# A change to a kernel

A Trainium2 kernel in raw Bass. Each change is traced through the code before it is run; then its result is given, and at the end why.

## The inputs

From the reference program:

~~~python
kernel_name = 'mk_perceiver_d1_seqx_r2_9a9650'
~~~

The reference program's inputs, by name, type and shape:

~~~text
x: float32 [16, 64, 512]
ctx_768: float32 [16, 1601, 384]
L0_xattn_ln1_g: float32 [512]
L0_xattn_ln1_b: float32 [512]
L0_xattn_ln2_g: float32 [384]
L0_xattn_ln2_b: float32 [384]
L0_xattn_Wq: float32 [512, 512]
L0_xattn_bq: float32 [512]
L0_xattn_Wk: float32 [384, 512]
L0_xattn_bk: float32 [512]
L0_xattn_Wv: float32 [384, 512]
L0_xattn_bv: float32 [512]
L0_xattn_Wo: float32 [512, 512]
L0_xattn_bo: float32 [512]
L0_attn_Wq: float32 [512, 512]
L0_attn_bq: float32 [512]
L0_attn_Wk: float32 [512, 512]
L0_attn_bk: float32 [512]
L0_attn_Wv: float32 [512, 512]
L0_attn_bv: float32 [512]
L0_attn_Wo: float32 [512, 512]
L0_attn_bo: float32 [512]
L0_attn_rel_emb: float32 [1023, 32]
L0_ffn_W1: float32 [2048, 512]
L0_ffn_b1: float32 [2048]
L0_ffn_W2: float32 [512, 2048]
L0_ffn_b2: float32 [512]
~~~

## The kernel

This version passes the check below. Parts that the changes do not touch are left out, as marked.

~~~python
from contextlib import ExitStack
import concourse.bass as bass
from concourse import mybir
F32 = mybir.dt.float32
F16 = mybir.dt.float16
BF16 = mybir.dt.bfloat16
ALU = mybir.AluOpType
ACT = mybir.ActivationFunctionType
AX = mybir.AxisListType
P = 128
def build_program(nc, A, out):
    B, L, D = A["x"].shape
    _, S, DC = A["ctx_768"].shape
    E = A["L0_xattn_Wq"].shape[1]
    ROWS = B * L
    NT = ROWS // P
    KD, KC, KE = D // P, DC // P, E // P
# ... lines 18 to 26 left out
    ctx = ExitStack()
    with ctx:
        def sb(name, shape, dt=F32):
            return ctx.enter_context(nc.sbuf_tensor(name, shape, dt))
# ... lines 31 to 37 stand in the diff
        ident_f = sb("ident_f", [P, P])
        ident_h = sb("ident_h", [P, P], F16)
        ones_h = sb("ones_h", [P, P], F16)
        minus_half = sb("minus_half", [P, 16])
        x_sb = sb("x_sb", [P, NT, D])
        VEC = {}
        rows = 0
        for key, n in (("xattn_ln1_g", KD), ("xattn_ln1_b", KD), ("xattn_bq", KE), ("xattn_bk", KE),
                       ("xattn_ln2_g", KC), ("xattn_ln2_b", KC), ("xattn_bv", KE), ("attn_bq", KD),
                       ("attn_bk", KD), ("ffn_b1", A["L0_ffn_b1"].shape[0] // P)):
# ... lines 48 to 64 left out
        area = sb("area", [P, AREA // 4])
        def carve(at, shape, dt=F32):
            size = 1
            for n in shape[1:]:
                size *= n
            size *= mybir.dt.size(dt)
            assert at % 4 == 0 and at + size <= AREA, (at, size)
            v = area[0:shape[0], at // 4:(at + size + 3) // 4]
            v = v if dt == F32 else v.bitcast(dt)
            if len(shape) > 2:
                letters = "abcde"[:len(shape) - 1]
                v = v.rearrange(f"p ({' '.join(letters)}) -> p {' '.join(letters)}", **{l: n for l, n in zip(letters[1:], shape[2:])})
            return v, at + (size + 3) // 4 * 4
        at = 0
        wq, at = carve(at, [P, KD, E])
        wk, at = carve(at, [P, KC, E])
        wqT, at = carve(at, [P, KE, D])
        wkT, at = carve(at, [P, KE, DC + 1])
        wqk, at = carve(at, [P, KD, DC + 1])
        xwo, _ = carve(0, [P, KE, D])
# ... lines 85 to 88 left out
        xwvo, at = carve(at, [P, KC, D])
        ln_st, ln_at = carve(at, [P, NT, 6])
        ln_mv, ln_at = carve(ln_at, [P, NT, 2])
        ln_ve, ln_at = carve(ln_at, [P, NT])
        ln_r, ln_at = carve(ln_at, [P, NT])
        abv, _ = carve(at, [P, D])
        xvo_bias, at = carve(at, [P, D])
        a_f, _ = carve(at, [P, KC + 1, 512])
        F = A["L0_ffn_b1"].shape[0]
        KF = F // P
        H = D // A["L0_attn_rel_emb"].shape[1]
        DH = D // H
        HC = P // DH
        HP = H // 2
        REL = 2 * L
# ... lines 104 to 110 stand in the diff
        small, at = carve(at, [P, 64])
        DENSE_BIG = at
        WPIECE = 4 * F // 4
# ... lines 114 to 120 left out
        a_all, at = carve(at, [P, B, NPART * KC + 1, L], BF16)
        raw = pair([P, NJ, DC])
        y, _ = carve(at - NJ * DC * 4, [P, NT, D])
# ... lines 124 to 137 left out
        mxa, at = carve(at, [P, L])
        mxb, at = carve(at, [P, L])
        mx, at = carve(at, [P, P])
        mq, at = carve(at, [L, 1])
        mbc, at = carve(at, [P, L])
        rz, at = carve(at, [P, L])
        at = 0
        awq, at = carve(at, [P, KD, D])
        awk, at = carve(at, [P, KD, D])
        awv, at = carve(at, [P, KD, D])
        awo, at = carve(at, [P, KD, D])
        assert at <= DENSE_KEPT
        at = DENSE_BIG
        w1T, at = carve(at, [P, KD, F], F16)
        w2T, at = carve(at, [P, KF, D], F16)
        c2T, at = carve(at, [P, KC, P])
# ... lines 154 to 161 stand in the diff
        early_wraw = [carve(at + i * WPIECE * 4, [P, WPIECE])[0] for i in range(2)]
        ssb, at = carve(at, [P, H, L])
        psb, at = carve(at, [P, H, L])
        ptT, at = carve(at, [P, HP, P])
        ctxT, at = carve(at, [P, KD, P])
        zn, at = carve(at, [P, D])
        zh, at = carve(at, [P, KD, P], F16)
        zl, at = carve(at, [P, KD, P], F16)
        wneg, _ = carve(at, [P, WPIECE], F16)
        wter = [carve(at + (i + 1) * WPIECE * 2, [P, WPIECE], F16)[0] for i in range(3)]
        gf, at = carve(at, [P, KF, P])
        gh, at = carve(at, [P, KF, P], F16)
        gl, at = carve(at, [P, KF, P], F16)
        xb2, at = carve(at, [P, D])
        ot, at = carve(at, [P, D])
        xc, at = carve(at, [P, D])
        zc, at = carve(at, [P, D])
# ... lines 179 to 184 left out
        STAT1, MV1, VE1, RS1, STAT2, MV2, VE2, RS2 = 0, 6, 8, 9, 10, 16, 18, 19
        WSUM, WSCALE, WTHR, WNTHR, BMAX, FS, FINV, BEXP = 20, 28, 30, 32, 39, 40, 41, 42
# ... lines 187 to 192 stand in the diff
                    "wk_loaded xvo_loaded").split()
        names += ("ln_stat ln_aggr ln_var ln_rstd ln_done xT_ready yT_out").split()
# ... lines 195 to 199 left out
        names += ("dense_loaded rows_loaded abv_loaded zeros_done anti_ready small_ps b1_step b1_max_step "
                    "small_step small_done wsum_done wthr_ready neg_done ternary_done turned_w_ps turned_w_taken "
# ... lines 202 to 204 left out
        names += ("q_ps q_taken k_ps k_taken v_ps v_taken relative_ps relative_taken skew_stored skew_loaded").split()
        names += ("att_scores_ps clip_done radd_done rowmax_done rowsub_done rowexp_done rowsum_done row_scale_step "
                    "probs_ready probs_turned probs_taken values_ps values_taken att_out_ps att_out_taken ln2_stats "
# ... lines 208 to 240 left out
        def w_piece(i):
            if i < NW // 2:
                return A["L0_ffn_W1"].rearrange("(c p) e -> p c e", p=P)[:, 4 * i:4 * i + 4, :]
            return A["L0_ffn_W2"].rearrange("(c p) e -> p c e", p=P)[:, i - 4:i - 3, :]
# ... lines 245 to 254 left out
        def at_least(eng, semaphore, value):
            if not (isinstance(value, int) and value <= 0):
                eng.wait_ge(semaphore, value)
        def wait_alone(eng, semaphore, value):
            eng.wait_ge(s["ident_ready"], 1)
            eng.wait_ge(semaphore, value)
        out_rows = out.rearrange("b l d -> (b l) d")
        def rows(t):
            return slice(t * P, (t + 1) * P) if isinstance(t, int) else bass.ds(t * P, P)
        def tile(t):
            return x_sb[:, t, :] if isinstance(t, int) else x_sb[:, bass.ds(t, 1), :].squeeze(1)
        def run_dense(eng, step):
# ... lines 267 to 273 stand in the diff
            step(NT + 1, False, False, True)
        block = ctx.enter_context(nc.Block())
        @block.sync
        def _(sp):
            sp.dma_start(wk[:, :, :], A["L0_xattn_Wk"].rearrange("(c p) e -> p c e", p=P)).then_inc(s["wk_loaded"], 16)
            sp.dma_start(wq[:, :, :], A["L0_xattn_Wq"].rearrange("(c p) e -> p c e", p=P)).then_inc(s["wq_loaded"], 16)
            for key, (r, n) in VEC.items():
                sp.dma_start(vec_rows[r:r + n, :], A["L0_" + key].rearrange("(c p) -> c p", p=P)).then_inc(s["vec_loaded"], 16)
            for t in range(NT):
                sp.dma_start(x_sb[:, t, :], A["x"].rearrange("b l d -> (b l) d")[t * P:(t + 1) * P, :]).then_inc(x_loaded[t // (NT // 2)], 16)
            def load_group(n, u, g):
# ... lines 285 to 287 left out
                sp.dma_start(raw[u][:, js[0]:js[-1] + 1, :], full[:, js[0]:js[-1] + 1, :]).then_inc(raw_loaded[u][g], 16)
                if g == NG - 1:
                    tail = ctx_in[n, FT * P:S, :] if isinstance(n, int) else ctx_in[bass.ds(n, 1), FT * P:S, :].squeeze(0)
                    sp.dma_start(raw[u][0:TAIL, FT, :], tail).then_inc(raw_loaded[u][g], 16)
            for g in range(NG):
                load_group(0, 0, g)
            sp.wait_ge(s["query_weights_ps"], 2 * KE + KD + 4)
            sp.dma_start(xwv, A["L0_xattn_Wv"].rearrange("(c p) e -> p c e", p=P)).then_inc(s["xvo_loaded"], 16)
            sp.dma_start(xwo, A["L0_xattn_Wo"].rearrange("(c p) e -> p c e", p=P)).then_inc(s["xvo_loaded"], 16)
            sp.wait_ge(s["xT_ready"], NT)
# ... lines 298 to 302 left out
            sp.wait_ge(s["folded_part"], NAF)
            load_a(0, 0)
            load_a(1, 1)
            def load_next(k, u, between=None):
                for g in range(NG):
                    wait_alone(sp, s["lo_ready"], NJ * 2 * k + NJ * u + GROUPS[g][-1] + 1)
# ... lines 309 to 311 left out
                wait_alone(sp, s["score_done"], NJ * 2 * k + NJ * (u + 1))
                load_a(2 * k + 2 + u, u)
            def load_for_sum(i):
                if i >= 4:
                    sp.wait_ge(s["wsum_done"], i - 3)
                src = w_piece(i)
                sp.dma_start(wsum_raw[:, i % 4, :].rearrange("p (c e) -> p c e", c=src.shape[1]), src).then_inc(wsum_loaded[i % 4], 16)
            load_next(0, 0)
            load_next(0, 1)
            sp.wait_ge(s["folded_part"], 2 * NAF)
            sp.wait_ge(s["xvo_ps"], XVO_ROW + 1)
# ... lines 323 to 325 left out
            for h in range(HC):
                sp.dma_start(rel_rows[:, h, :], A["L0_attn_rel_emb"][first_rel:first_rel + REL, :]).then_inc(s["rows_loaded"], 16)
            for dst, key in ((xbo, "xattn_bo"), (abo, "attn_bo"), (fb2, "ffn_b2")):
                sp.dma_start(dst, A["L0_" + key].partition_broadcast(P)).then_inc(s["rows_loaded"], 16)
# ... lines 330 to 335 left out
            sp.wait_ge(s["wsum_done"], NW)
            for dst, key in ((awq, "attn_Wq"), (awk, "attn_Wk"), (awv, "attn_Wv"), (awo, "attn_Wo")):
                sp.dma_start(dst, A["L0_" + key].rearrange("(c p) e -> p c e", p=P)).then_inc(s["dense_loaded"], 16)
            with sp.Fori(2, B // 2 - 1) as k:
                load_next(k, 0)
                load_next(k, 1)
            sp.wait_ge(s["context_ready"], B)
            def load_w(i):
                if i in W_BEFORE:
                    sp.wait_ge(s["ternary_done"], W_BEFORE[i] + 1)
                src = w_piece(i)
                sp.dma_start(wraw[W_BUF[i]].rearrange("p (c e) -> p c e", c=src.shape[1]), src).then_inc(wraw_loaded[W_BUF[i]], 16)
# ... lines 348 to 359 stand in the diff
                for v in range(2):
                    src = bass.AP(tensor=skew.tensor, offset=v * L * H * REL + L - 1, ap=[[H * REL - 1, L], [REL, H], [1, L]])
                    sp.dma_start(rsk[v * L:(v + 1) * L, :, :], src).then_inc(s["skew_loaded"], 16)
            def store(t):
                wait_alone(sp, s["out_ready"], t + 1)
                sp.dma_start(out_rows[rows(t), :], ot).then_inc(s["stored"], 16)
# ... lines 366 to 374 left out
            run_dense(sp, dense)
            sp.wait_ge(s["stored"], 16 * NT)
        @block.gpsimd
        def _(pool):
# ... lines 379 to 388 left out
            for i in range(4):
                sl = slice(NT // 2 * (i % 2), NT // 2 * (i % 2 + 1))
                pool.wait_ge(s["ln_var"], i + 1)
                pool.tensor_tensor(ln_r[:, sl], ln_ve[:, sl], minus_half[:, 0:NT // 2], ALU.pow).then_inc(s["ln_rstd"], 1)
# ... lines 393 to 423 left out
            with pool.Fori(1, B // 2 - 1) as k:
# ... lines 425 to 436 left out
            pool.wait_ge(s["rows_loaded"], 16 * (HC + 3))
            pool.tensor_tensor(xbo, xbo, xvo_bias, ALU.add).then_inc(s["x_biased"], 1)
            pool.wait_ge(s["x_biased"], 1)
            def with_bias(ts):
# ... lines 441 to 448 stand in the diff
                if isinstance(t, int) and t == 0:
                    with_bias(range(1, NT))
                if att:
                    pw(VE2, RS2, t - 1, "ln2_var", "ln2_rstd")
                    pool.wait_ge(s["att_out_taken"], t)
                    at_least(pool, s["out_ready"], t - 1)
                    pool.tensor_tensor(xb2, zc, fb2, ALU.add).then_inc(s["residual2_ready"], 1)
            run_dense(pool, dense)
        @block.scalar
        def _(act):
            act.wait_ge(s["ident_ready"], 1)
            act.copy(ident_h[:, :], ident_f[:, :]).then_inc(s["ident_ready"], 1)
            act.copy(ones_h[:, :], ones_f[:, :]).then_inc(s["ident_ready"], 1)
            act.wait_ge(s["vec_ready"], 2)
            for e in range(KE):
                act.wait_ge(s["query_weights_ps"], e + 1)
                act.copy(wkT[:, e, 0:DC], tb[e][:, 0:DC]).then_inc(s["query_weights_out"], 1)
            for e in range(KE):
                act.wait_ge(s["query_weights_ps"], KE + e + 1)
                act.copy(wqT[:, e, :], tb[e]).then_inc(s["query_weights_out"], 1)
            act.wait_ge(s["query_weights_ps"], 2 * KE + 2)
            for e in range(KE):
                act.activation(wkT[:, e, DC:DC + 1], u_ps[:, e:e + 1], ACT.Identity, bias=col("xattn_bk", e), scale=1.0).then_inc(s["query_weights_out"], 1)
            act.wait_ge(s["query_weights_ps"], 2 * KE + 2)
            for e in range(KE):
                act.activation(t_vec[:, e:e + 1], u_ps[:, KE + e:KE + e + 1], ACT.Identity, bias=col("xattn_bq", e), scale=1.0).then_inc(s["query_weights_out"], 1)
            for c in range(KD):
                act.wait_ge(s["query_weights_ps"], 2 * KE + 3 + c)
                act.activation(wqk[:, c, :], tb[c][:, 0:DC + 1], ACT.Identity, bias=0.0, scale=col("xattn_ln1_g", c)).then_inc(s["query_weights_out"], 1)
            act.wait_ge(s["query_weights_ps"], 2 * KE + KD + 4)
            act.copy(u_const[:, :], u_ps[:, 8:8 + KC]).then_inc(s["query_weights_out"], 1)
            act.copy(c_const[:, :], u_ps[:, 16:17]).then_inc(s["query_weights_out"], 1)
            def rows_out(h):
                for t in range(NT // 2 * h, NT // 2 * (h + 1)):
                    act.wait_ge(s["xT_ready"], t + 1)
                    act.copy(yT_all[:, :, t * P:(t + 1) * P], xb3[t % 3][:, :].rearrange("p (c r) -> p c r", c=KD)).then_inc(s["yT_out"], 1)
            def parts_out(h, part, cs=range(KC + 1)):
                HB = 512 // L
                for c in cs:
                    act.wait_ge(s["folded_f32"], NAF * h + (KC + 1) * part + c + 1)
                    if c < KC:
                        dst = a_all[:, h * HB:(h + 1) * HB, KC * part + c, :]
                        act.copy(dst, a_f[:, c, :].rearrange("p (b l) -> p b l", l=L)).then_inc(s["folded_part"], 1)
# ... lines 492 to 495 left out
            def xvo_out(i, src):
                act.wait_ge(s["xvo_ps"], i + 1)
                if i == 0:
                    for e in range(KE):
                        act.activation(sv_vec[:, e:e + 1], src[:, e:e + 1], ACT.Identity, bias=col("xattn_bv", e), scale=1.0).then_inc(s["xvo_taken"], 1)
                elif i <= XVO_TURNED:
                    act.copy(wvT[:, i - 1, :], src[:, 0:DC]).then_inc(s["xvo_taken"], 1)
                elif i < XVO_ROW:
                    m = i - XVO_TURNED - 1
                    act.activation(xwvo[:, m, :], src[:, :], ACT.Identity, bias=0.0, scale=col("xattn_ln2_g", m)).then_inc(s["xvo_taken"], 1)
                else:
                    act.copy(xvo_bias, src[:, :]).then_inc(s["xvo_taken"], 1)
# ... lines 508 to 515 left out
            def norm(k, u, j):
# ... lines 517 to 519 left out
                act.activation(raw[u][0:m, j, :], raw[u][0:m, j, :], ACT.Identity, bias=nb[u][0:m, j:j + 1],
                               scale=rs[u][0:m, j:j + 1]).then_inc(s["key_normed"], 1)
            def high_part(k, u, j):
# ... lines 523 to 526 left out
                act.copy(xh[u][0:m, j, :], raw[u][0:m, j, :]).then_inc(s["hi_ready"], 1)
            def exps(k, u):
                n = 2 * k + u
                act.wait_ge(s["sub_done"], n + 1)
                act.activation(pf[u][:, :, :], pf[u][:, :, :], ACT.Exp, bias=0.0, scale=1.0).then_inc(s["exp_done"], 1)
            def p_high(k, u):
                n = 2 * k + u
                act.wait_ge(s["exp_done"], n + 1)
                act.copy(ph[u][:, :, :], pf[u][:, :, :]).then_inc(s["ph_ready"], 1)
# ... lines 536 to 565 left out
            with act.Fori(2, B // 2 - 1) as k:
# ... lines 567 to 572 left out
            def gelus(t, f4s):
                for f4 in f4s:
                    act.wait_ge(s["hidden_ps"], 4 * t + f4 + 1)
                    if f4 % 2 == 0:
                        at_least(act, s["gelu_low_ready%d" % (f4 // 2)], t)
                    for f in range(4):
                        act.activation(gf[:, 4 * f4 + f, :], FBANK[f4][:, f * P:(f + 1) * P], ACT.Gelu, bias=col("ffn_b1", 4 * f4 + f),
                                       scale=1.0).then_inc(s["gelu_done"], 1)
            def row_exp(t):
                act.wait_ge(s["rowsub_done"], t + 1)
                act.activation(psb, ssb, ACT.Exp, bias=0.0, scale=1.0).then_inc(s["rowexp_done"], 1)
# ... lines 584 to 590 stand in the diff
                at_least(act, s["v_ps"], t)
                act.copy(yT.rearrange("p a b -> p (a b)"), ws[:, :]).then_inc(s["yT_taken"], 1)
            def q_out(t):
                act.wait_ge(s["q_ps"], t + 1)
                for m in range(KD):
# ... lines 596 to 615 stand in the diff
                act.copy(zh.rearrange("p a b -> p (a b)"), ww[:, :]).then_inc(s["z_high_ready"], 1)
            def turned_out(t, place):
                if not isinstance(t, int) or t > 1:
                    return
                for g in TURN_AT[t].get(place, []):
                    act.wait_ge(s["turned_w_ps"], g + 1)
                    i, half = g // 2, g % 2
                    src = u_ps[:, :].bitcast(F16)
                    if i < NW // 2:
                        act.copy(w1T[:, 2 * half:2 * half + 2, 4 * i * P:4 * (i + 1) * P], src.rearrange("p (o f) -> p o f", o=2)).then_inc(s["turned_w_taken"], 1)
                    else:
                        act.copy(w2T[:, 8 * half:8 * half + 8, (i - 4) * P:(i - 3) * P], src.rearrange("p (f o) -> p f o", f=8)).then_inc(s["turned_w_taken"], 1)
            def dense(t, proj, att, ffn):
# ... lines 629 to 639 left out
                    row_exp(t - 1)
                if proj:
                    q_out(t)
# ... lines 643 to 649 stand in the diff
                for place in ("att_turn", "values", "att_values", "att_o"):
                    turned_out(t, place)
            run_dense(act, dense)
        @block.tensor
        def _(pe):
# ... lines 655 to 688 left out
            def turn_rows(h):
                for t in range(NT // 2 * h, NT // 2 * (h + 1)):
                    pe.wait_ge(s["ln_done"], NT + t + 1)
# ... lines 692 to 695 left out
            def fold(h, m, dst):
                if m == 0:
                    pe.wait_ge(s["yT_out"], NT // 2 * (h + 1))
# ... lines 699 to 732 left out
            pe.wait_ge(s["yT_out"], NT)
# ... lines 734 to 822 left out
            def small_sums():
                pe.wait_ge(s["anti_ready"], 1)
                pe.wait_ge(s["rows_loaded"], 16 * (HC + 3))
                pe.matmul(wr[:, 0:REL], rel_rows.rearrange("r h d -> r (h d)"), anti_f[:, :], start=True, stop=True).then_inc(s["small_ps"], 1)
                pe.wait_ge(s["wsum_done"], NW)
                pe.matmul(ww[:, 0:NW], ones_f[:, :], sm(WSUM, NW), start=True, stop=True).then_inc(s["small_ps"], 1)
                pe.wait_ge(s["b1_step"], 1)
                pe.transpose(gbank[0][0:1, 0:P], sm(BMAX), ident_f[:, :]).then_inc(s["small_ps"], 1)
                pe.wait_ge(s["b1_step"], 2)
                pe.matmul(gbank[1][:, 0:2], ones_f[0:1, :], small[0:1, 44:46], start=True, stop=True).then_inc(s["small_ps"], 1)
            def turn_w(t, place):
                if not isinstance(t, int) or t > 1:
                    return
                for g in TURN_AT[t].get(place, []):
                    i, half = g // 2, g % 2
                    pe.wait_ge(s["ternary_done"], i + 1)
                    at_least(pe, s["turned_w_taken"], g)
                    for b in range(8):
                        at = (b % 4) * D + (2 * half + b // 4) * P if i < NW // 2 else (8 * half + b) * P
                        ins = pe.transpose(u_ps[:, b * P // 2:(b + 1) * P // 2].bitcast(F16), wter[i % 3][:, at:at + P], ident_h[:, :])
                    ins.then_inc(s["turned_w_ps"], 1)
            def xattn_o(t):
                pe.wait_ge(s["context_tile_ready"], t + 1)
                at_least(pe, s["att_out_taken"], t - 1)
                for c in range(KC):
# ... lines 848 to 860 stand in the diff
                    if f4 == 0:
                        pe.wait_ge(s["z_low_ready"], t + 1)
# ... lines 863 to 870 left out
            def att_turn(t):
                pe.wait_ge(s["probs_ready"], t + 1)
                for i in range(2):
                    for q in range(4):
                        hp = 4 * i + q
                        ins = pe.transpose(gbank[i][:, q * P:(q + 1) * P], psb[:, 2 * hp:2 * hp + 2, :].rearrange("p a b -> p (a b)"), ident_f[:, :])
# ... lines 877 to 882 left out
            def ffn_out(t, quarters):
                half = quarters[0] // 2
                pe.wait_ge(s["gelu_low_ready%d" % half], t + 1)
                if quarters[0] == 0:
                    at_least(pe, s["out_ready"], t)
                for f in range(KF // 4 * quarters[0], KF // 4 * (quarters[-1] + 1)):
                    for g in (gh, gl):
                        ins = pe.matmul(u_ps[:, :], g[:, f, :], w2T[:, f, :], start=(f == 0 and g is gh), stop=(f == KF - 1 and g is gl))
                if quarters[-1] == 3:
# ... lines 892 to 904 stand in the diff
                    pe.wait_ge(s["gelu_done"], KF * (t - 2) + (12 if w is awq else 16))
                for m in range(KD):
                    for c in range(KD):
# ... lines 908 to 928 stand in the diff
                for c in range(KD):
                    ins = pe.transpose(ww[:, c * P:(c + 1) * P], zn[:, c * P:(c + 1) * P], ident_f[:, :])
                ins.then_inc(s["z_turned"], 1)
            def dense(t, proj, att, ffn):
# ... lines 933 to 950 left out
                if ffn:
                    ffn_in(t - 2, [3])
# ... lines 953 to 959 stand in the diff
                    turn_w(t, "k")
                if ffn:
# ... lines 962 to 964 left out
                if proj:
                    relative(t)
# ... lines 967 to 973 stand in the diff
                    values(t)
                turn_w(t, "values")
# ... lines 976 to 987 left out
        def _(dve):
# ... lines 989 to 1000 left out
            def variances(k, u, g):
# ... lines 1002 to 1005 left out
                dve.tensor_scalar(ve[u][:, sl], mv[u][:, sl, 1], EPS, None, ALU.add).then_inc(s["var_ready"], 1)
# ... lines 1007 to 1018 left out
            def row_stats(i, h):
                src = (x_sb, y)[i]
                half = range(NT // 2 * h, NT // 2 * (h + 1))
                for t in half:
                    if i == 0:
                        dve.wait_ge(x_loaded[h], 16 * (NT // 2))
                    else:
                        dve.wait_ge(s["ln_done"], t + 1)
                    dve.bn_stats(ln_st[:, t, :], src[:, t, :]).then_inc(s["ln_stat"], 1)
                for t in half:
                    dve.wait_ge(s["ln_stat"], NT * i + t + 1)
                    dve.bn_aggr(ln_mv[:, t, :], ln_st[:, t, :]).then_inc(s["ln_aggr"], 1)
                dve.wait_ge(s["ln_aggr"], NT * i + half[-1] + 1)
                dve.tensor_scalar(ln_ve[:, half[0]:half[-1] + 1], ln_mv[:, half[0]:half[-1] + 1, 1], EPS, None, ALU.add).then_inc(s["ln_var"], 1)
            def row_norm(i, h):
                src = (x_sb, y)[i]
# ... lines 1035 to 1080 left out
            def max_rest(k, u):
# ... lines 1082 to 1085 left out
                dve.tensor_tensor(mxb[0:TAIL, :], mxb[0:TAIL, :], scores_ps[u][0:TAIL, FT * L:NJ * L], ALU.max).then_inc(s["max_tail"], 1)
# ... lines 1087 to 1097 left out
            def subtract_max(k, u):
# ... lines 1099 to 1101 left out
                dve.tensor_tensor(pf[u][:, :, :], scores_ps[u][:, 0:NJ * L].rearrange("p (t q) -> p t q", q=L),
                                  mbc[:, :].unsqueeze(1).to_broadcast([P, NJ, L]), ALU.subtract).then_inc(s["sub_done"], 1)
            def context(k, u):
# ... lines 1105 to 1108 left out
                dve.tensor_tensor(cT[:, :, bass.ds(n * L, L)], u_ps[:, 0:KC * L].rearrange("p (c q) -> p c q", q=L),
                                  rz[:, :].unsqueeze(1).to_broadcast([P, KC, L]), ALU.mult).then_inc(s["context_ready"], 1)
# ... lines 1111 to 1150 left out
            def link(ins):
                chain[0] += 1
                ins.then_inc(s["small_step"], 1)
                dve.wait_ge(s["small_step"], chain[0])
            def small_values():
                dve.wait_ge(s["small_ps"], 3)
                dve.tensor_reduce(small[0:1, 44:45], gbank[0][0:1, 0:P], AX.X, ALU.max).then_inc(s["b1_max_step"], 1)
                dve.tensor_reduce(small[0:1, 45:46], gbank[0][0:1, 0:P], AX.X, ALU.max).then_inc(s["b1_max_step"], 1)
                dve.wait_ge(s["b1_max_step"], 2)
                dve.tensor_scalar(ksc[:, :], vec[:, VEC["attn_bk"][0]:VEC["attn_bk"][0] + KD], DH ** -0.5, None, ALU.mult).then_inc(s["b1_step"], 1)
                for w in range(2):
                    link(dve.tensor_reduce(sm(WSCALE + w), ww[:, NW // 2 * w:NW // 2 * (w + 1)], AX.X, ALU.add))
                link(dve.tensor_scalar(sm(WTHR, 2), sm(WSCALE, 2), 1.0 / (F * D), 1e-8, ALU.mult, ALU.max))
# ... lines 1164 to 1166 left out
                dve.wait_ge(s["small_ps"], 4)
                INT = mybir.dt.int32
                link(dve.tensor_scalar(sm(BEXP), gbank[1][:, 0:1], float(D), None, ALU.add))
# ... lines 1170 to 1179 stand in the diff
                at_least(dve, s["ternary_done"], i)
                dve.tensor_scalar(wneg, wraw[W_BUF[i]], sm(WNTHR + i // 4), None, ALU.is_lt).then_inc(s["neg_done"], 1)
                dve.wait_ge(s["neg_done"], i + 1)
                at_least(dve, s["turned_w_ps"], 2 * (i - 2))
# ... lines 1184 to 1188 left out
            def context_tile(t):
                at_least(dve, s["xattn_ps"], t)
                src = cT[:, :, t * P:(t + 1) * P] if isinstance(t, int) else cT[:, :, bass.ds(t * P, P)]
                dve.tensor_copy(c2T, src).then_inc(s["context_tile_ready"], 1)
            def layer_norm(t, src, dst, stat, mvc, vec_, rsc, names):
                a, b, c_, d_, e_ = names
                dve.bn_stats(sm(stat, 6), src).then_inc(s[a], 1)
# ... lines 1196 to 1198 left out
                dve.tensor_scalar(sm(vec_), sm(mvc + 1), EPS, None, ALU.add).then_inc(s[c_], 1)
                dve.wait_ge(s[d_], t + 1)
                dve.tensor_scalar(dst, src, sm(mvc), sm(rsc), ALU.subtract, ALU.mult).then_inc(s[e_], 1)
# ... lines 1202 to 1208 stand in the diff
                dve.wait_ge(s["radd_done"], t + 1)
                dve.tensor_reduce(rows16[:, 0, :], ssb, AX.X, ALU.max).then_inc(s["rowmax_done"], 1)
                dve.wait_ge(s["rowmax_done"], t + 1)
                dve.tensor_tensor(ssb, ssb, rows16[:, 0, :].unsqueeze(2).to_broadcast([P, H, L]), ALU.subtract).then_inc(s["rowsub_done"], 1)
            def softmax_b(t):
                dve.wait_ge(s["rowexp_done"], t + 1)
                dve.tensor_reduce(rows16[:, 1, :], psb, AX.X, ALU.add).then_inc(s["rowsum_done"], 1)
# ... lines 1216 to 1221 left out
                lk(dve.tensor_scalar(rows16[:, 3, :], rows16[:, 3, :], 1e-8, None, ALU.add), 3)
                lk(dve.reciprocal(rows16[:, 4, :], rows16[:, 3, :]), 4)
                lk(dve.tensor_tensor(rows16[:, 4, :], rows16[:, 4, :], rows16[:, 2, :], ALU.mult), 5)
                dve.tensor_tensor(psb, psb, rows16[:, 4, :].unsqueeze(2).to_broadcast([P, H, L]), ALU.mult).then_inc(s["probs_ready"], 1)
            def x1(t):
                dve.wait_ge(s["x_biased"], t + 2)
                dve.wait_ge(s["xattn_ps"], t + 1)
                dve.tensor_tensor(xc, tile(t), ws[:, :], ALU.add).then_inc(s["xattn_taken"], 1)
                dve.wait_ge(s["xattn_taken"], t + 1)
                dve.tensor_tensor(tile(t), xc, abo, ALU.add).then_inc(s["residual_ready"], 1)
                layer_norm(t, xc, yn, STAT1, MV1, VE1, RS1, ("ln1_stats", "ln1_moments", "ln1_var", "ln1_rstd", "y_ready"))
            def x2(t):
                dve.wait_ge(s["residual_ready"], t + 1)
                dve.wait_ge(s["att_out_ps"], t + 1)
                at_least(dve, s["residual2_ready"], t)
                dve.tensor_tensor(zc, tile(t), ws[:, :], ALU.add).then_inc(s["att_out_taken"], 1)
                dve.wait_ge(s["att_out_taken"], t + 1)
                layer_norm(t, zc, zn, STAT2, MV2, VE2, RS2, ("ln2_stats", "ln2_moments", "ln2_var", "ln2_rstd", "z_ready"))
            def gelu_parts(t, half):
                sl = slice(KF // 2 * half, KF // 2 * (half + 1))
                dve.wait_ge(s["gelu_done"], KF * t + KF // 2 * (half + 1))
                if half == 0:
                    at_least(dve, s["ffn_out_ps"], t)
                dve.tensor_scalar(gh[:, sl, :], gf[:, sl, :], sm(FS), None, ALU.mult).then_inc(s["gelu_high_ready"], 1)
                dve.wait_ge(s["gelu_high_ready"], 2 * t + half + 1)
# ... lines 1247 to 1267 stand in the diff
            def result(t):
                dve.wait_ge(s["ffn_out_ps"], t + 1)
                dve.wait_ge(s["residual2_ready"], t + 1)
                at_least(dve, s["stored"], 16 * t)
                dve.scalar_tensor_tensor(out=ot, in0=u_ps[:, :], scalar=sm(FINV), in1=xb2, op0=ALU.mult, op1=ALU.add).then_inc(s["out_ready"], 1)
            def dense(t, proj, att, ffn):
# ... lines 1274 to 1280 left out
                if proj and not (isinstance(t, int) and t == NT - 1):
# ... lines 1282 to 1293 left out
                if first == 1:
                    ternary(6)
# ... lines 1296 to 1303 stand in the diff
                    ternary(2)
                    ternary(3)
# ... lines 1306 to 1327 left out
~~~

## The check

Each version is built for the chip and then run in the instruction-level simulator with its race detector on. The run must end, and the outputs must be finite and agree with the reference within bounds. A version can fail by a data race, a semaphore race, a deadlock, NaN or inf, wrong values, a read of memory that it has not written, or a refusal by the build. The simulator fills memory that was never written with NaN and refuses most reads of bytes that still belong to an earlier tile.

## Change 1, to the kernel above

~~~diff
--- before.py
+++ after.py
@@ -31,7 +31,8 @@
         def sem(name):
             return ctx.enter_context(nc.semaphore(name))
         bank = [ctx.enter_context(nc.psum_tensor(f"bank{i}", [P, 512], F32)) for i in range(2)]
-        scores_ps = [ctx.enter_context(nc.psum_tensor(f"scores_ps{i}", [P, 1024], F32)) for i in range(2)]
+        s_ps = ctx.enter_context(nc.psum_tensor("s_ps", [P, 2048], F32))
+        scores_ps = [s_ps[:, 0:1024], s_ps[:, 1024:2048]]
         u_ps = ctx.enter_context(nc.psum_tensor("u_ps", [P, 512], F32))
         max_ps = ctx.enter_context(nc.psum_tensor("max_ps", [P, 512], F32))
         ones_f = sb("ones_f", [P, P])
@@ -104,7 +105,7 @@
         MAXP = (A["L0_attn_rel_emb"].shape[0] + 1) // 2
         rows16, _ = carve(at, [P, 5, H])
         rel_rows, at = carve(at, [REL, HC, DH])
-        relbd, at = carve(at, [P, HC, REL])
+        relT, at = carve(at, [P, REL])
         xbo, at = carve(at, [P, D])
         abo, at = carve(at, [P, D])
         fb2, at = carve(at, [P, D])
@@ -154,8 +155,8 @@
         yn, at = carve(at, [P, D])
         yT, at = carve(at, [P, KD, P])
         q2T, at = carve(at, [P, KD, P])
-        kbd, at = carve(at, [P, KD, 2, HC, L])
-        vbd, at = carve(at, [P, HP, 2, 2, DH])
+        k2T, at = carve(at, [P, KD, P])
+        v2, at = carve(at, [P, 2, D // 2])
         anti_f, _ = carve(at, [P, P])
         gs, at = carve(at, [P, H, REL])
         rsk, at = carve(at, [P, H, L])
@@ -187,6 +188,7 @@
         ksc = sm(48, KD)
         skew = nc.dram_tensor("skew", (P, H * REL), F32, kind="Internal").ap()
         ws, wr, ww = bank[0], bank[1], max_ps
+        hbank = [s_ps[:, 512 * i:512 * (i + 1)] for i in range(HC)]
         gbank = [scores_ps[1][:, 0:512], scores_ps[1][:, 512:1024]]
         names = []
         names += ("consts_ready ident_ready sel_ready padding_set vec_loaded vec_turned vec_ready wq_loaded "
@@ -267,7 +269,7 @@
             step(0, True, False, False)
             step(1, True, True, False)
             step(2, True, True, True)
-            with eng.Fori(3, NT - 1) as t:
+            for t in range(3, NT - 1):
                 step(t, True, True, True)
             step(NT - 1, True, True, True)
             step(NT, False, True, True)
@@ -348,12 +350,15 @@
             for i in range(4):
                 load_w(i)
             sp.wait_ge(s["x_biased"], 1)
-            sp.dma_start(abv, A["L0_attn_bv"].partition_broadcast(P)).then_inc(s["abv_loaded"], 16)
+            for o in range(2):
+                half = A["L0_attn_bv"].rearrange("(c o n) -> o c n", o=2, n=P)[o]
+                sp.dma_start(abv[o * L:(o + 1) * L, 0:D // 2].rearrange("p (c n) -> p c n", n=P),
+                             half.partition_broadcast(L)).then_inc(s["abv_loaded"], 16)
             for i in range(4, 6):
                 load_w(i)
             def skew_store(t):
                 at_least(sp, s["radd_done"], t)
-                sp.wait_ge(s["relative_taken"], KD * (t + 1))
+                sp.wait_ge(s["relative_taken"], HC * (t + 1))
                 sp.dma_start(skew, gs.rearrange("p h r -> p (h r)")).then_inc(s["skew_stored"], 16)
             def skew_load(t):
                 sp.wait_ge(s["skew_stored"], 16 * (t + 1))
@@ -441,8 +446,6 @@
                 for t in ts:
                     pool.tensor_tensor(x_sb[:, t, :], x_sb[:, t, :], xbo, ALU.add).then_inc(s["x_biased"], 1)
             with_bias([0])
-            pool.memset(kbd, 0.0).then_inc(s["zeros_done"], 1)
-            pool.memset(vbd, 0.0).then_inc(s["zeros_done"], 1)
             def dense(t, proj, att, ffn):
                 if proj:
                     pw(VE1, RS1, t, "ln1_var", "ln1_rstd")
@@ -584,7 +587,7 @@
             def pt_out(t):
                 for i in range(2):
                     act.wait_ge(s["probs_turned"], 2 * t + i + 1)
-                    at_least(act, s["values_ps"], 2 * t)
+                    at_least(act, s["values_ps"], t)
                     act.copy(ptT[:, 4 * i:4 * i + 4, :].rearrange("p a b -> p (a b)"), gbank[i]).then_inc(s["probs_taken"], 1)
             def yT_out(t):
                 act.wait_ge(s["y_turned"], t + 1)
@@ -596,20 +599,16 @@
                     act.activation(q2T[:, m, :], wr[:, m * P:(m + 1) * P], ACT.Identity, bias=col("attn_bq", m), scale=1.0).then_inc(s["q_taken"], 1)
             def k_out(t):
                 if isinstance(t, int) and t == 0:
-                    act.wait_ge(s["zeros_done"], 2)
                     act.wait_ge(s["small_done"], 1)
                 act.wait_ge(s["k_ps"], t + 1)
                 for m in range(KD):
-                    for h in range(HC):
-                        act.activation(kbd[h * DH:(h + 1) * DH, m, :, h, :],
-                                       ww[h * DH:(h + 1) * DH, m * P:(m + 1) * P].rearrange("p (b j) -> p b j", b=2), ACT.Identity,
-                                       bias=ksc[h * DH:(h + 1) * DH, m:m + 1], scale=DH ** -0.5).then_inc(s["k_taken"], 1)
-            def g_out(t, cs):
-                for c in cs:
-                    act.wait_ge(s["relative_ps"], KD * t + c + 1)
-                    if c == cs[0]:
-                        at_least(act, s["skew_stored"], 16 * t)
-                    act.copy(gs[:, HC * c:HC * (c + 1), :].rearrange("p a b -> p (a b)"), gbank[c % 2]).then_inc(s["relative_taken"], 1)
+                    act.activation(k2T[:, m, :], ww[:, m * P:(m + 1) * P], ACT.Identity, bias=ksc[:, m:m + 1],
+                                   scale=DH ** -0.5).then_inc(s["k_taken"], 1)
+            def g_out(t):
+                act.wait_ge(s["relative_ps"], t + 1)
+                at_least(act, s["skew_stored"], 16 * t)
+                for h in (2, 3, 0, 1):
+                    act.copy(gs[:, KD * h:KD * (h + 1), :].rearrange("p a b -> p (a b)"), hbank[h]).then_inc(s["relative_taken"], 1)
             def z_out(t):
                 act.wait_ge(s["z_turned"], t + 1)
                 at_least(act, s["hidden_ps"], 4 * t)
@@ -643,7 +642,7 @@
                     turned_out(t, "q")
                     k_out(t)
                     turned_out(t, "k")
-                    g_out(t, range(KD))
+                    g_out(t)
                 turned_out(t, "relative")
                 if att:
                     pt_out(t - 1)
@@ -848,13 +847,15 @@
                     ins = pe.matmul(ws[:, :], c2T[:, c, :], xwvo[:, c, :], start=(c == 0), stop=(c == KC - 1))
                 ins.then_inc(s["xattn_ps"], 1)
             def att_scores(t):
-                pe.wait_ge(s["k_taken"], KD * HC * (t + 1))
+                pe.wait_ge(s["k_taken"], KD * (t + 1))
                 pe.wait_ge(s["q_taken"], KD * (t + 1))
-                at_least(pe, s["values_taken"], 4 * t)
+                at_least(pe, s["values_taken"], t)
+                at_least(pe, s["probs_taken"], 2 * t)
                 for c in range(KD):
                     for v in range(2):
-                        ins = pe.matmul(scores_ps[0][v * L:(v + 1) * L, c * HC * L:(c + 1) * HC * L], q2T[:, c, v * L:(v + 1) * L],
-                                        kbd[:, c, v, :, :].rearrange("p h j -> p (h j)"), start=True, stop=True)
+                        for h in range(HC):
+                            ins = pe.matmul(hbank[h][v * L:(v + 1) * L, c * L:(c + 1) * L], q2T[h * DH:(h + 1) * DH, c, v * L:(v + 1) * L],
+                                            k2T[h * DH:(h + 1) * DH, c, v * L:(v + 1) * L], start=True, stop=True)
                 ins.then_inc(s["att_scores_ps"], 1)
             def ffn_in(t, f4s):
                 for f4 in f4s:
@@ -892,13 +893,15 @@
                     ins.then_inc(s["ffn_out_ps"], 1)
             def att_values(t):
                 pe.wait_ge(s["probs_taken"], 2 * (t + 1))
-                pe.wait_ge(s["v_taken"], 4 * (t + 1))
-                for i in range(2):
-                    for q in range(4):
-                        hp = 4 * i + q
-                        ins = pe.matmul(scores_ps[0][:, hp * P:(hp + 1) * P], vbd[:, hp, :, :, :].rearrange("p a b c -> p (a b c)"), ptT[:, hp, :],
-                                        start=True, stop=True)
-                    ins.then_inc(s["values_ps"], 1)
+                pe.wait_ge(s["v_taken"], t + 1)
+                for c2 in range(KD // 2):
+                    for v in range(2):
+                        for h in range(HC):
+                            for o in range(2):
+                                ins = pe.matmul(hbank[o][h * DH:(h + 1) * DH, c2 * P + v * L:c2 * P + (v + 1) * L],
+                                                v2[o * L:(o + 1) * L, v, c2 * P + h * DH:c2 * P + (h + 1) * DH],
+                                                ptT[o * L:(o + 1) * L, 2 * h + c2, v * L:(v + 1) * L], start=True, stop=True)
+                ins.then_inc(s["values_ps"], 1)
             def q_or_k(t, dst, w, done, ffn):
                 pe.wait_ge(s["yT_taken"], t + 1)
                 if ffn:
@@ -908,21 +911,27 @@
                         ins = pe.matmul(dst[:, m * P:(m + 1) * P], w[:, c, m * P:(m + 1) * P], yT[:, c, :], start=(c == 0), stop=(c == KD - 1))
                 ins.then_inc(s[done], 1)
             def att_o(t):
-                pe.wait_ge(s["values_taken"], 4 * (t + 1))
+                pe.wait_ge(s["values_taken"], t + 1)
                 for c in range(KD):
                     ins = pe.matmul(ws[:, :], ctxT[:, c, :], awo[:, c, :], start=(c == 0), stop=(c == KD - 1))
                 ins.then_inc(s["att_out_ps"], 1)
             def relative(t):
                 pe.wait_ge(s["q_taken"], KD * (t + 1))
+                at_least(pe, s["clip_done"], t)
                 at_least(pe, s["probs_taken"], 2 * (t - 1))
                 for c in range(KD):
-                    if c >= 2:
-                        pe.wait_ge(s["relative_taken"], KD * t + c - 1)
-                    pe.matmul(gbank[c % 2], q2T[:, c, :], relbd.rearrange("p h r -> p (h r)"), start=True, stop=True).then_inc(s["relative_ps"], 1)
+                    for h in range(HC):
+                        ins = pe.matmul(hbank[h][:, c * REL:(c + 1) * REL], q2T[h * DH:(h + 1) * DH, c, :], relT[h * DH:(h + 1) * DH, :],
+                                        start=True, stop=True)
+                ins.then_inc(s["relative_ps"], 1)
             def values(t):
                 pe.wait_ge(s["q_taken"], KD * (t + 1))
-                for c in range(KD):
-                    ins = pe.matmul(wr[:, :], yT[:, c, :], awv[:, c, :], start=(c == 0), stop=(c == KD - 1))
+                for v in range(2):
+                    for c in range(KD):
+                        w = awv[:, c, :].rearrange("p (c o n) -> p o c n", o=2, n=P)
+                        for o in range(2):
+                            ins = pe.matmul(wr[o * L:(o + 1) * L, v * (D // 2):(v + 1) * (D // 2)], yT[:, c, v * L:(v + 1) * L], w[:, o, :, :],
+                                            start=(c == 0), stop=(c == KD - 1))
                 ins.then_inc(s["v_ps"], 1)
             def z_turn(t):
                 pe.wait_ge(s["z_ready"], t + 1)
@@ -953,7 +962,7 @@
                 if proj:
                     if isinstance(t, int) and t == 0:
                         pe.wait_ge(s["small_done"], 1)
-                    at_least(pe, s["v_taken"], 4 * t)
+                    at_least(pe, s["v_taken"], t)
                     q_or_k(t, wr, awq, "q_ps", ffn)
                     turn_w(t, "q")
                     q_or_k(t, ww, awk, "k_ps", ffn)
@@ -967,7 +976,7 @@
                 turn_w(t, "relative")
                 if att:
                     if proj:
-                        pe.wait_ge(s["relative_taken"], KD * (t + 1))
+                        pe.wait_ge(s["relative_taken"], HC * t + 2)
                     att_turn(t - 1)
                 turn_w(t, "att_turn")
                 if proj and ffn:
@@ -1170,10 +1179,7 @@
                 link(dve.tensor_scalar(sm(BEXP).bitcast(INT), sm(BEXP).bitcast(INT), 0x7F800000, None, ALU.bitwise_and))
                 link(dve.tensor_scalar(sm(FS).bitcast(INT), sm(BEXP).bitcast(INT), -1.0, float((127 + 14 + 127) << 23), ALU.mult, ALU.add))
                 link(dve.tensor_scalar(sm(FINV).bitcast(INT), sm(BEXP).bitcast(INT), 1.0, float(-(14 << 23)), ALU.mult, ALU.add))
-                link(dve.memset(relbd, 0.0))
-                for h in range(HC - 1):
-                    link(dve.tensor_copy(relbd[h * DH:(h + 1) * DH, h, :], wr[h * DH:(h + 1) * DH, 0:REL]))
-                dve.tensor_copy(relbd[(HC - 1) * DH:, HC - 1, :], wr[(HC - 1) * DH:, 0:REL]).then_inc(s["small_done"], 1)
+                dve.tensor_copy(relT, wr[:, 0:REL]).then_inc(s["small_done"], 1)
             def ternary(i):
                 dve.wait_ge(s["wthr_ready"], 2)
                 dve.wait_ge(wraw_loaded[W_BUF[i]], 16 * (W_BUF[:i + 1].count(W_BUF[i])))
@@ -1202,7 +1208,7 @@
             def softmax_a(t):
                 dve.wait_ge(s["att_scores_ps"], t + 1)
                 at_least(dve, s["rowexp_done"], t)
-                dve.tensor_scalar(ssb.rearrange("p a b -> p (a b)"), scores_ps[0][:, :], 1e5, -1e5, ALU.min, ALU.max).then_inc(s["clip_done"], 1)
+                dve.tensor_scalar(ssb.rearrange("p (h c) b -> p h (c b)", h=HC), s_ps[:, :].rearrange("p (h n) -> p h n", h=HC)[:, :, 0:KD * L], 1e5, -1e5, ALU.min, ALU.max).then_inc(s["clip_done"], 1)
                 dve.wait_ge(s["clip_done"], t + 1)
                 dve.wait_ge(s["skew_loaded"], 32 * (t + 1))
                 dve.tensor_tensor(ssb, ssb, rsk, ALU.add).then_inc(s["radd_done"], 1)
@@ -1247,21 +1253,13 @@
                 dve.scalar_tensor_tensor(out=gl[:, sl, :], in0=gf[:, sl, :], scalar=sm(FS), in1=gh[:, sl, :], op0=ALU.mult,
                                          op1=ALU.subtract).then_inc(s["gelu_low_ready%d" % half], 1)
             def ctx_out(t):
-                dve.wait_ge(s["values_ps"], 2 * (t + 1))
-                pv = scores_ps[0][:, :].rearrange("p (hc two r) -> p two hc r", two=2, r=P)
-                for v in range(2):
-                    for b2 in range(2):
-                        dve.tensor_copy(ctxT[v * L:(v + 1) * L, :, b2 * L:(b2 + 1) * L],
-                                        pv[b2 * L:(b2 + 1) * L, v, :, b2 * L:(b2 + 1) * L]).then_inc(s["values_taken"], 1)
+                dve.wait_ge(s["values_ps"], t + 1)
+                dve.tensor_copy(ctxT.rearrange("p (c o) r -> p o c r", o=2),
+                                s_ps[:, 0:1024].rearrange("p (o x) -> p o x", o=2)[:, :, 0:2 * P].rearrange("p o (c r) -> p o c r", r=P)).then_inc(s["values_taken"], 1)
             def v_out(t):
                 dve.wait_ge(s["v_ps"], t + 1)
-                src = wr[:, :].rearrange("p (hp v d) -> p hp v d", v=2, d=DH)
-                bias = abv.rearrange("p (hp v d) -> p hp v d", v=2, d=DH)
-                for v in range(2):
-                    for b2 in range(2):
-                        r = slice(b2 * L, (b2 + 1) * L)
-                        dve.tensor_tensor(vbd[v * L:(v + 1) * L, :, b2, v, :], src[r, :, v, :], bias[r, :, v, :],
-                                          ALU.add).then_inc(s["v_taken"], 1)
+                dve.tensor_tensor(v2, wr[:, :].rearrange("p (v x) -> p v x", v=2), abv[:, 0:D // 2].unsqueeze(1).to_broadcast([P, 2, D // 2]),
+                                  ALU.add).then_inc(s["v_taken"], 1)
             def z_low(t):
                 dve.wait_ge(s["z_high_ready"], t + 1)
                 dve.tensor_tensor(zl.rearrange("p a b -> p (a b)"), ww[:, :], zh.rearrange("p a b -> p (a b)"), ALU.subtract).then_inc(s["z_low_ready"], 1)
@@ -1296,8 +1294,7 @@
                 if att:
                     ctx_out(t - 1)
                 if first == 0:
-                    dve.wait_ge(s["zeros_done"], 2)
-                    dve.wait_ge(s["abv_loaded"], 16)
+                    dve.wait_ge(s["abv_loaded"], 32)
                 if proj:
                     v_out(t)
                 if first == 0:
~~~

### Trace

1. The hunks, in order.
- PSUM: one `s_ps` of 2048 fp32, four banks; `scores_ps` becomes two views of it.
- `relbd` becomes `relT` [P, REL].
- `kbd`, `vbd` become `k2T` and `v2`; later carves move down.
- `hbank[h]`: the four banks. `gbank` remains `hbank[2]`, `hbank[3]`.
- `run_dense`: the `Fori` becomes a Python loop.
- `abv`: two half loads, total 32; `skew_store` waits HC per step.
- Pool: the two memsets go, and with them the two `zeros_done` waits.
- ACT: `pt_out` counts, `k_out`, `g_out` in order 2, 3, 0, 1.
- PE: `att_scores`, `att_values`, `att_o`, `relative`, `values`, and two waits in `dense`.
- DVE: `relT` copy, `softmax_a` over four banks, `ctx_out`, `v_out`.

2. Shapes. The old `att_values` ran two groups of four `hp`, so HP = 8 and H = 16; `relative` used two banks for `KD` chunks of 512. With D = 512: KD = 4, DH = 32, HC = 4; two batches per 128 rows give L = 64, REL = 128. Then `hbank[h][:, c * REL:(c + 1) * REL]` ends at 512, exactly one bank. The PSUM total is unchanged: 2 + 4 + 1 + 1 banks.

3. Does the head order agree everywhere? `g_out` puts bank h into `gs[:, 4h:4h+4]`, so slot = 4h + c. `softmax_a` writes `ssb` as "(h c) b", the same slot. The skew AP steps slots uniformly. `att_turn` pairs slots 2hp, 2hp+1 with hp = 2h + c2 and parity o = c % 2. `att_values` reads `ptT[o * L:(o + 1) * L, 2 * h + c2, ...]`. It agrees.

4. Values. `w[:, o, :, :]` picks columns (2·c2 + o)·128 + n, so `v2[o*64 + j, v, c2*128 + n]` is token j of batch v, chunk 2·c2 + o. `abv` rows o*64.. hold `bv` rearranged "(c o n)" at o, the same columns; `v_out` broadcasts over v. The output `hbank[o][h*32.., c2*128 + v*64..]` goes by `ctx_out` into "(c o)", chunk 2·c2 + o. First trip c2 = 0, o = 0 is chunk 0; last is c2 = 1, o = 1, chunk 3. The arithmetic is intact.

5. Row tiles. The Trainium skill's PSUM page says different row tiles must not access one bank at the same time. In `relative` and `att_scores` the row tile is h and so is the bank. In `att_values` the 64-row tile is o and the bank is o. `values` contracts all 128 rows into two column tiles of `wr`, which may share a bank. No clash inside a loop.

6. Accumulation bits. In `values` the groups for o = 0 and o = 1 are open together, on partitions 0–63 and 64–127, hence different quadrants. Group v = 1 starts only after v = 0 has issued c = 3, and its `start` clears bits, not data. Other new matmuls are single start/stop. No partial sum is lost.

7. Operands. Row starts 0/32/64/96 and output starts 0/32/64/96 are tile positions that the TensorE page allows. `ctx_out` has three free dims on both sides; `softmax_a` has [P, 4, 256] on both. The moving operand of `values` is [128, 2, 128] against a [64, 256] output: 256 elements each, in the same order. The Trainium skill gives no rule requiring equal ranks, so this stays a small build risk.

8. Counts. `v_taken`: one per step; `att_values(t)` waits t + 1, `q_or_k` at t waits t. `values_ps` and `values_taken`: one each. `k_taken`: KD = 4 per step against `KD * (t + 1)`. `relative_taken`: 4 per step; `skew_store` waits 4(t + 1). `relative_ps`: one. `abv_loaded`: 32, the full total. `small_done`: still one increment.

9. Bank reuse, middle trip t = 4. `relative(4)` overwrites the scores of tile 3: `clip_done` >= 4 closes that. The `gbank` turn of tile 2: `probs_taken` >= 6. The context of tile 2 in banks 0 and 1: `att_scores(3)` waited `values_taken` >= 3, earlier on PE. `att_turn(3)` needs banks 2 and 3 drained: `HC * 4 + 2` = 18, and `g_out` drains 2, 3 first. `att_values(3)` writes banks 0 and 1: `probs_taken` >= 8 comes from `pt_out(3)`, which ACT runs after `g_out(4)`; ScalarE is strict FIFO, so the drain precedes it. `att_scores(4)`: `probs_taken` >= 8 and `values_taken` >= 4.

10. First trip: `att_scores(0)`. Both `at_least` values are 0; `k_taken` >= 4 precedes `g_out(0)` on ACT. Does anything keep it behind the drain of `hbank`? No wait inside the function does. The place of its call is left out. Between `relative(0)` and the end of step 0, `turn_w` at "relative", "att_turn", "values" waits `turned_w_taken` of the previous group, and `turned_out(t, "relative")` and later places follow `g_out` on ACT. Two groups placed there close the matter; `TURN_AT` is left out. This is the thinnest ordering, neither shown open nor shown closed.

11. `FBANK`. `q_or_k` waits `gelu_done` 12 before `wr` and 16 before `ww`, so f4 = 2 and 3 seem to use those. If f4 = 0 and 1 use `gbank`, the new scores in banks 2 and 3 meet `ffn_in`. Its printed wait is `z_low_ready`; DVE's order of `softmax_a` and `z_low` is left out, as is the definition of `FBANK`. Nothing printed shows a conflict.

12. SBUF reuse. `k2T` for tile t is written after `k_ps`, issued behind `att_scores(t - 1)` since `q_out` needs the same order for `q2T`. `v2`: `ctx_out(t - 1)` waits `values_ps` >= t before `v_out(t)`. `ptT`: `values_ps` >= t. `abv` shares bytes with `xvo_bias`, and `x_biased` >= 1 precedes the load.

13. Removed blocks. The zeros served block-diagonal operands; `k2T`, `v2` and `relT` are written whole before being read, `relT` under `small_done`. The moved carves shrink; phase-one overlays lie partly in lines left out.

14. The unrolled loop passes integers. `turn_w` returns for t > 1, `with_bias` tests t == 0, and the last-tile test names NT - 1, which is outside range(3, NT - 1). Slices take integers as they do for t = 2.

15. Weighing. The index algebra, counts and reuse waits printed all hold. The riskiest access is `att_scores` writing all four banks that `g_out` drains; for t >= 1 `at_least(pe, s["probs_taken"], 2 * t)` closes it, and for t = 0 it leans on unseen `turn_w` waits. A data race there is the main alternative. The forecast is a pass, with moderate confidence.

Verdict before the run: it passes the check (chance of passing: 62 in 100).

### Result

The version failed with a data race.

~~~text
RaceCondition: Single-core race (core 0)
WRITE(area) without proper synchronization with prior op WRITE(area) which is DVE instruction #88, but this WRITE is only synchronized with DVE instructions through #85.
Prior Instruction I-8193 : DVE TensorScalarPtr wait:S[folded_ps]>=4 out=[dt.float32@area_set+12296:[[44360, 128], [1, 512]]] in=[dt.float32@s_ps_set+1536:[[2048, 128], [1, 512]], dt.float32@c_const_set:[[1, 128], [1, 1]], 0.04419417382415922] op0=AluOpType.add reverse0=False op1=AluOpType.mult reverse1=False apply_transpose=False is_tensor_scalar_addr=False is_scalar_tensor_tensor=False is_tensor_tensor_scan=False negate_second_output=False  update:S[folded_f32]++1
Current Instruction I-838 : ACT TensorCopy wait:S[folded_f32]>=1 out=[dt.bfloat16@area_set+25232:[[88720, 128], [640, 8], [1, 64]]] in=[dt.float32@area_set+10760:[[44360, 128], [1, 512]]]  update:S[folded_part]++1
~~~

## Trying a fix

The ACT copy in parts_out, I-838, writes BF16 offset 25232, fp32 word 12616, the start of a_all. It waits folded_f32 >= 1, while DVE instruction #88, I-8193, writes a_f chunk 3 at words 12296 to 12807. a_f starts at 10760, the copy's input, and spans 4 * 512 words. Behind 10760 the old carves took 128 + 512 + 3 * 512 + 64 words, so a_all likely began at 13000. `relT, at = carve(at, [P, REL])` took 384 words less and moved it inside a_f. A repair must keep a_all clear of a_f; padding behind relT does so without serialising the folds. k2T and v2 likewise moved anti_f, gs and later overlays down 2048 words; padding behind v2 restores the addresses for which the ordering was written.

~~~diff
--- before.py
+++ after.py
@@ -107,4 +107,5 @@
         rel_rows, at = carve(at, [REL, HC, DH])
         relT, at = carve(at, [P, REL])
+        at += (HC - 1) * REL * 4
         xbo, at = carve(at, [P, D])
         abo, at = carve(at, [P, D])
@@ -158,4 +159,5 @@
         k2T, at = carve(at, [P, KD, P])
         v2, at = carve(at, [P, 2, D // 2])
+        at += (KD * 2 * HC * L + HP * 4 * DH - KD * P - D) * 4
         anti_f, _ = carve(at, [P, P])
         gs, at = carve(at, [P, H, REL])
~~~

The first pad returns a_all to word 13000, 192 words above the end of a_f. The second returns anti_f and everything behind it to its former address, so the area total is that of the passing kernel. No count or wait changes. The main risk is a fault hidden so far: att_scores(0) writes all four banks without a printed wait on the drains of g_out(0). Left-out bank sharing by FBANK is a smaller one. Chance of passing: 66 in 100.

The patched version passed the check.

The run confirms that the two pads together end the reported overlap and expose no further fault in the check; the patched version was not run on a chip. The first pad cures it and adds no wait. The second rests on a guess at left-out overlays. Both give up SBUF space that the smaller carves freed. A pad just before `DENSE_BIG = at` would also return `a_all` to word 13000, but it would leave `small` at words 12552 to 12615, inside `a_f`; with the pad behind `relT` it starts at word 12936, above `a_f`. No run tried that other place.

## Why change 1 failed

The deciding rule is that writes by two engines to the same place need an ordering. The message enforces it, and the Trainium skill's overview page says that engines synchronize only through semaphores. `a_f, _ = carve(at, [P, KC + 1, 512])` does not advance `at`, so only the size of the carves behind it kept `a_all` clear. Before the change `relbd`'s size did that, and no wait was needed. A chip would be harmed: whichever write lands second destroys the other's data (not run).

The trace in hindsight. Step 13 went wrong. It wrote "The moved carves shrink; phase-one overlays lie partly in lines left out" and moved on, as if smaller carves could only help. Step 1 said that later carves move down only beside `k2T` and `v2`; beside `relT` it did not note that `xbo` to `small`, and what is carved behind them, move down too.

The printed `a_f` carve stands above and discards its end. Setting its (KC + 1) × 512 words against the carves from `rel_rows` to `small` gives the test. The printed `tb[c][:, 0:DC + 1]`, if a bank of 512, allows KC up to 3, and at 3 the need is 2048 against 1856, where the old carves gave 2240. The exact KC, 3, comes from the input list: `ctx_768` has DC = 384, and KC = DC // P.

Step 15 put the risk in PSUM, at `att_scores` for t = 0. The patched version keeps those PSUM lines and passes, so that suspicion was not the fault the checker met. Step 12 claimed the order behind `k2T` without a printed line for it.

To carry over. When a carve shrinks in a hand-laid area, recompute the start of every later carve against each earlier overlay whose returned end is thrown away, and check that the overlay still ends before buffers live at the same time.
